# A change to a kernel

A Trainium2 kernel in Tile for eight cores. Each change is traced through the code before it is run; then its result is given, and at the end why.

## The inputs

From the reference program:

~~~python
kernel_name = 'mk_perceiver_d1_seqx_r4_b4b042'
~~~

The reference program's inputs, by name, type and shape, before any split over the cores:

~~~text
x: bfloat16 [4, 256, 256]
ctx_768: bfloat16 [4, 4096, 192]
L0_xattn_Wq: bfloat16 [256, 256]
L0_xattn_bq: bfloat16 [256]
L0_xattn_Wk: bfloat16 [192, 256]
L0_xattn_bk: bfloat16 [256]
L0_xattn_Wv: bfloat16 [192, 256]
L0_xattn_bv: bfloat16 [256]
L0_xattn_Wo: bfloat16 [256, 256]
L0_xattn_bo: bfloat16 [256]
L0_attn_Wq: bfloat16 [256, 256]
L0_attn_Wk: bfloat16 [256, 256]
L0_attn_Wv: bfloat16 [256, 256]
L0_attn_Wo: bfloat16 [256, 256]
L0_ffn_W1: bfloat16 [8, 256, 1024]
L0_ffn_b1: bfloat16 [8, 1024]
L0_ffn_W2: bfloat16 [8, 1024, 256]
L0_ffn_b2: bfloat16 [8, 256]
L0_ffn_Wr: bfloat16 [256, 8]
L0_ffn_br: bfloat16 [8]
~~~

## The kernel

This version passes the check below. Parts that the changes do not touch are left out, as marked.

~~~python
import numpy as np
import ml_dtypes
import concourse.bass as bass
import concourse.tile as tile
from concourse import mybir
from concourse.libnrt import PhysicalAddress, logical_to_physical_core_id
from concourse.kernels.custom_comms.operand import get_peer_info
BF = mybir.dt.bfloat16
F32 = mybir.dt.float32
AF = mybir.ActivationFunctionType
OP = mybir.AluOpType
AX = mybir.AxisListType
ds = bass.ds
N_CORES = 8
GROUPS = [list(range(N_CORES))]
def input_shard_spec():
    ab = ("core_a", "core_b")
    return {
        "x": (ab, None, None),
        "ctx_768": (ab, None, None),
        "L0_xattn_Wq": (None, "hbm"),
        "L0_xattn_bq": ("hbm",),
        "L0_xattn_Wk": (None, "hbm"),
        "L0_xattn_bk": ("hbm",),
        "L0_xattn_Wv": (None, "hbm"),
    }
def _tables():
    ch = np.arange(128)
    d = ch % 16
    inv = 1.0 / 10000.0 ** (np.arange(0, 16, 2, dtype=np.float64) / 16.0)
    f = inv[d % 8]
    sign = np.where(d < 8, -1.0, 1.0)
    rope = np.zeros((2, 128, 2, 2, 192), np.float32)
    perm = np.zeros((2, 128, 192), np.float32)
    for p in range(2):
        order = np.concatenate([p * 64 + np.arange(64), (1 - p) * 64 + np.arange(64)])
        for blk in range(2):
            pos = np.concatenate([order[:64], order]).astype(np.float64) + 128 * blk
            ang = f[:, None] * pos[None, :]
            rope[p, :, blk, 0] = np.cos(ang)
            rope[p, :, blk, 1] = np.sin(ang) * sign[:, None]
        perm[p, order, np.arange(128)] = 1.0
        perm[p, :, 128:] = order[:, None] <= order[None, :64]
    hm = np.zeros((128, 4), np.float32)
    hm[ch, (ch % 64) // 16] = 1.0
    ident = np.zeros((128, 384), np.float32)
    ident[:, :128] = np.eye(128)
    ident[:, 128:] = np.repeat(hm, 64, axis=1)
    return (rope.reshape(256, 2, 2, 192), perm.reshape(256, 192).astype(ml_dtypes.bfloat16),
            hm, ident.astype(ml_dtypes.bfloat16))
def _peer(arm, rank):
    base = arm.logical - arm.logical % N_CORES
    phys = logical_to_physical_core_id(base + rank, arm.node_id_4)
    dst = PhysicalAddress.from_phys(int(phys) % 128, node_id=arm.pa.node_id)
    return get_peer_info(arm.pa, dst)
def _after(tc, inst, other):
    tc.add_manual_dep(
        inst.ins, other.ins.name,
        mybir.DependencyInfo(mybir.DependencyClass.NoSync, mybir.DependencyReason.DATA), reason="engine order",
    )
def kernel(tc: tile.TileContext, ins: dict, outs: list) -> None:
# ... lines 62 to 69 left out
    W1, b1 = ins["L0_ffn_W1"], ins["L0_ffn_b1"]
    Wd, b2 = ins["L0_ffn_W2"], ins["L0_ffn_b2"]
    Wr, br = ins["L0_ffn_Wr"], ins["L0_ffn_br"]
    rope_np, perm_np, hmask_np, ident_np = _tables()
    t_rope = nc.inline_tensor(rope_np, "t_rope")
    t_perm = nc.inline_tensor(perm_np, "t_perm")
    t_hmask = nc.inline_tensor(hmask_np, "t_hmask")
    t_ident = nc.inline_tensor(ident_np, "t_ident")
    from contextlib import ExitStack
    with ExitStack() as es:
        cst = es.enter_context(tc.sbuf_pool(name="cst", bufs=1))
        wrk = es.enter_context(tc.sbuf_pool(name="wrk", bufs=2))
        ppool = es.enter_context(tc.sbuf_pool(name="ppool", bufs=3))
        psS = es.enter_context(tc.psum_pool(name="psS", bufs=2))
        psP = es.enter_context(tc.psum_pool(name="psP", bufs=2))
        psO = es.enter_context(tc.psum_pool(name="psO", bufs=1))
        nc.scalar.preload_act_table_set("natural_log_exp_and_others")
        x_sb = cst.tile([128, 2, 256], BF, name="x_sb")
        nc.sync.dma_start(out=x_sb[:, 0, :], in_=x[0, 0:128, :])
        sizes = [128, 128] + [256] * 7
        ctx_p = ctx[0, :, :].rearrange("(i two) d -> i (two d)", two=2)
        ctxT = []
        pos = 0
        def load_ctx():
            nonlocal pos
            n = sizes[len(ctxT)]
            t = cst.tile([128, 3, n], BF, name=f"ctxT{len(ctxT)}")
            nc.sync.dma_start_transpose(out=t[:], in_=ctx_p[pos : pos + n])
            pos += n
            ctxT.append(t)
        wkv = cst.tile([128, 2, 4, 128], BF, name="wkv")
        zt = cst.tile([128, 512], BF, name="zt")
# ... lines 102 to 104 left out
        mhalf = cst.tile([128, 8], F32, name="mhalf")
        nc.vector.memset(mhalf[:], -0.5)
        epsc = cst.tile([128, 1], F32, name="epsc")
        nc.vector.memset(epsc[:], 1e-5)
        ones = cst.tile([1, 128], BF, name="ones")
        nc.vector.memset(ones[:], 1.0)
        ecst = cst.tile([128, 8], F32, name="ecst")
        nc.vector.memset(ecst[:], float(np.e))
        def load_w(eng, j, W, piece):
            src, dst = {0: (W[0:128, :], wkv[:, j, 0, :]), 1: (W[128:192, :], wkv[0:64, j, 1, :]),
                        2: (W[0:64, :], wkv[64:128, j, 2, :]), 3: (W[64:192, :], wkv[:, j, 3, :])}[piece]
            eng.dma_start(out=dst, in_=src)
        bqr = cst.tile([1, 128], BF, name="bqr")
        nc.sync.dma_start(out=bqr[:], in_=bq.rearrange("(o c) -> o c", o=1))
        load_ctx()
        load_w(nc.sync, 0, Wk, 3)
        hmask = cst.tile([128, 4], F32, name="hmask")
        bkr = cst.tile([1, 128], BF, name="bkr")
        load_w(nc.gpsimd, 0, Wk, 0)
        load_w(nc.gpsimd, 0, Wk, 1)
        nc.gpsimd.dma_start(out=bkr[:], in_=bk.rearrange("(o c) -> o c", o=1))
        nc.gpsimd.dma_start(out=hmask[:], in_=t_hmask[:, :])
        load_w(nc.gpsimd, 0, Wk, 2)
        for i in range(4):
            load_w(nc.gpsimd, 1, Wv, i)
        nc.gpsimd.dma_start(out=x_sb[:, 1, :], in_=x[0, 128:256, :])
        warm2 = cst.tile([128, 8], F32, name="warm2")
        nc.gpsimd.tensor_tensor(out=warm2[:, 0:1], in0=ecst[:, 0:1], in1=mhalf[:, 0:1], op=OP.pow)
        apar = nc.scalar.partition_id() % 2
        perm = cst.tile([128, 192], BF, name="perm")
        nc.scalar.dma_start(out=perm[:], in_=t_perm[ds(apar * 128, 128), :])
        wq = cst.tile([128, 2, 128], BF, name="wq")
        nc.scalar.dma_start(out=wq[:], in_=Wq.rearrange("(t p) c -> p t c", p=128))
        load_ctx()
        ident = cst.tile([128, 384], BF, name="ident")
        idn = ident[:, 0:128]
# ... lines 141 to 144 left out
        par = pid % 2
        opar = 1 - par
        wo = cst.tile([128, 2, 256], BF, name="wo")
        nc.sync.dma_start(out=wo[:, 0, :], in_=Wo[ds(par * 128, 128), :])
        nc.sync.dma_start(out=wo[:, 1, :], in_=Wo[ds(opar * 128, 128), :])
        wt = {}
        for n in "qkvo":
            wt[n] = cst.tile([128, 2, 256], BF, name=f"w2{n}T")
            nc.sync.dma_start_transpose(out=wt[n][:], in_=W2[n][:, :])
        xo = cst.tile([128, 2, 256], BF, name="xo")
        for blk in range(2):
            nc.sync.dma_start(out=xo[0:64, blk, :], in_=x[0, ds(par * 64 + 128 * blk, 64), :])
            nc.sync.dma_start(out=xo[64:128, blk, :], in_=x[0, ds(opar * 64 + 128 * blk, 64), :])
        rope = cst.tile([128, 2, 2, 192], F32, name="rope")
        nc.sync.dma_start(out=rope[:], in_=t_rope[ds(par * 128, 128), :, :, :])
        stg = cst.tile([66, 128], BF, name="stg")
        nc.sync.dma_start(out=stg[0:64, :], in_=b1.rearrange("e (t p) -> (e t) p", p=128))
        nc.sync.dma_start(out=stg[64:65, :], in_=bv[ds(par * 128, 128)].rearrange("(o p) -> o p", o=1))
        nc.sync.dma_start(out=stg[65:66, :], in_=bv[ds(opar * 128, 128)].rearrange("(o p) -> o p", o=1))
        bor = cst.tile([1, 256], BF, name="bor")
        nc.sync.dma_start(out=bor[:], in_=bo.rearrange("(o c) -> o c", o=1))
        wr = cst.tile([128, 2, 8], BF, name="wr")
        nc.sync.dma_start(out=wr[:], in_=Wr.rearrange("(t p) e -> p t e", p=128))
        brr = cst.tile([1, 8], BF, name="brr")
        nc.sync.dma_start(out=brr[:], in_=br.rearrange("(o e) -> o e", o=1))
        b2s = cst.tile([8, 256], BF, name="b2s")
        nc.sync.dma_start(out=b2s[:], in_=b2[:, :])
        w1 = cst.tile([128, 8, 2, 1024], BF, name="w1")
        wd = cst.tile([128, 8, 8, 256], BF, name="wd")
        for e in range(8):
            nc.sync.dma_start(out=w1[:, e, :, :], in_=W1[e].rearrange("(t p) h -> p t h", p=128))
        def load_down():
            nc.vector.memset(wd[:, :, 0, 0:2], 0.0)
            for e in range(8):
                nc.sync.dma_start(out=wd[:, e, :, :], in_=Wd[e].rearrange("(t p) d -> p t d", p=128))
        def normalise(src, dst, P, pool_pow=True, mid=None):
            st = wrk.tile([128, 6], F32, name="ln_st")
            mv = wrk.tile([128, 2], F32, name="ln_mv")
            rs = wrk.tile([128, 1], F32, name="ln_rs")
            ve = wrk.tile([128, 1], F32, name="ln_ve")
            nc.vector.bn_stats(out=st[0:P, :], in_=src)
            nc.vector.bn_aggr(out=mv[0:P, :], in_=st[0:P, :])
            if pool_pow:
                nc.vector.tensor_scalar(out=ve[0:P], in0=mv[0:P, 1:2], scalar1=1e-5, scalar2=None, op0=OP.add)
                nc.gpsimd.tensor_tensor(out=rs[0:P], in0=ve[0:P], in1=mhalf[0:P, 0:1], op=OP.pow)
            else:
                nc.scalar.activation(out=ve[0:P], in_=mv[0:P, 1:2], func=AF.Ln, bias=epsc[0:P, :])
                nc.scalar.activation(out=rs[0:P], in_=ve[0:P], func=AF.Exp, scale=-0.5)
            if mid is not None:
                mid()
            nc.vector.tensor_scalar(
                out=dst, in0=src, scalar1=mv[0:P, 0:1], scalar2=rs[0:P, :], op0=OP.subtract, op1=OP.mult
            )
        qbd = [None, None]
        xns = [cst.tile([128, 256], BF, name=f"xn{blk}") for blk in range(2)]
        def queries_ln(blk):
            normalise(x_sb[:, blk, :], xns[blk][:], 128, pool_pow=(blk == 1))
        def queries(blk):
            xn = xns[blk]
            tp = psP.tile([128, 2, 128], F32, name="tpq", tag="pj")
            for t in range(2):
                nc.tensor.matmul(out=tp[:, t, :], lhsT=xn[:, t * 128 : (t + 1) * 128], rhs=perm[:, 0:128], start=True, stop=True)
            xnT = cst.tile([128, 2, 128], BF, name=f"xnT{blk}")
            nc.vector.tensor_copy(out=xnT[:], in_=tp[:])
            yield
            qp = psP.tile([128, 128], F32, name="qp", tag="pj")
            nc.tensor.matmul(out=qp[:], lhsT=bqr[:], rhs=ones[:], start=True, stop=False)
            for t in range(2):
                nc.tensor.matmul(out=qp[:], lhsT=wq[:, t, :], rhs=xnT[:, t, :], start=False, stop=(t == 1))
            qb = cst.tile([128, 4, 128], BF, name=f"qbd{blk}")
            nc.vector.tensor_tensor(
                out=qb[:], in0=qp[:].unsqueeze(1).to_broadcast([128, 4, 128]),
                in1=hmask[:].unsqueeze(2).to_broadcast([128, 4, 128]), op=OP.mult,
            )
            qbd[blk] = qb
            yield
        tiles = [(c, a) for c, n in enumerate(sizes) for a in range(n // 64)]
        first = [tiles.index((c, 0)) for c in range(len(sizes))]
        kT = [cst.tile([128, 2 * n], BF, name=f"kT{c}") for c, n in enumerate(sizes)]
        vAll = cst.tile([128, 32, 8, 17], BF, name="vAll")
        nc.vector.memset(vAll[:, :, :, 16:17], 1.0)
        bkc = cst.tile([128, 1], F32, name="bkc")
        def warm_up(n):
            wp = psS.tile([128, 1024], F32, name="wp", tag="s")
            for i in range(n):
                nc.tensor.matmul(out=wp[:, 0:512], lhsT=zt[:, 0:128], rhs=zt[:], start=True, stop=True)
        def key_bias():
            bp = psP.tile([128, 1], F32, name="bkp", tag="pj")
            nc.tensor.matmul(out=bp[:], lhsT=bkr[:], rhs=ones[:, 0:1], start=True, stop=True)
            nc.vector.tensor_copy(out=bkc[:], in_=bp[:])
        def keep_warm():
            for k in range(2):
                nc.tensor.matmul(
                    out=o_bank[k][:, 272:512], lhsT=zt[64 * k : 64 * k + 64, 0:128], rhs=zt[64 * k : 64 * k + 64, 0:240],
                    start=False, stop=False, skip_group_check=True,
                )
        def project_k(c, o):
            n = sizes[c]
            kp = psP.tile([128, 256], F32, name="kp", tag="pj")
            for i in range(2):
                nc.tensor.matmul(
                    out=kp[:, 0:n], lhsT=wkv[:, 0, 2 * o + i, :], rhs=ctxT[c][:, o + i, :], start=(i == 0), stop=(i == 1)
                )
            nc.vector.tensor_scalar(out=kT[c][:, o * n : (o + 1) * n], in0=kp[:, 0:n], scalar1=bkc[:], scalar2=None, op0=OP.add)
        def project_v(c, o):
            nh = sizes[c] // 128
            vp = psP.tile([128, 2, 128], F32, name="vp", tag="pj")
            for h in range(nh):
                for i in range(2):
                    nc.tensor.matmul(
                        out=vp[:, h, :], lhsT=ctxT[c][:, o + i, h * 128 : (h + 1) * 128], rhs=wkv[:, 1, 2 * o + i, :],
                        start=(i == 0), stop=(i == 1),
                    )
            f = first[c] + o * nh
            nc.vector.tensor_copy(out=vAll[:, f : f + nh, :, 0:16], in_=vp[:, 0:nh, :].rearrange("p a (h d) -> p a h d", d=16))
        o_bank = [psO.tile([128, 512], F32, name=f"o_ps{k}") for k in range(2)]
        o_ps = [t[:, 0:272].rearrange("p (b h d) -> p b h d", b=2, h=8) for t in o_bank]
        NU = 32
        s_t, p_t = {}, {}
        last_exp = [None]
        def scores(blk, u):
            c, a = tiles[u]
            s_t[blk, u] = psS.tile([128, 1024], F32, name="s", tag="s")
            for r in range(2):
                nc.tensor.matmul(
                    out=s_t[blk, u][:, r * 512 : (r + 1) * 512], lhsT=kT[c][64 * r : 64 * r + 64, a * 128 : (a + 1) * 128],
                    rhs=qbd[blk][64 * r : 64 * r + 64, :, :], start=True, stop=True,
                )
        def expo(blk, u):
            p = ppool.tile([128, 8, 128], BF, name="p", tag="p")
            p_t[blk, u] = p
            last_exp[0] = nc.scalar.activation(
                out=p[:].rearrange("p a b -> p (a b)"), in_=s_t[blk, u][:], func=AF.Exp, scale=0.25
            )
        def av(blk, u):
            for h in range(8):
                for kh in range(2):
                    nc.tensor.matmul(
                        out=o_ps[kh][:, blk, h, :], lhsT=p_t[blk, u][64 * kh : 64 * kh + 64, h, :],
                        rhs=vAll[64 * kh : 64 * kh + 64, u, h, :],
                        start=(u == 0 and h == 0), stop=(u == NU - 1 and h == 7), skip_group_check=True,
                    )
        xb = cst.tile([128, 2, 256], F32, name="xb")
        b1c = cst.tile([128, 8, 8], F32, name="b1c")
        wrot = {}
        def constants():
            for n in "qk":
                wrot[n] = cst.tile([128, 2, 256], BF, name=f"w2{n}R")
                s4 = wt[n][:].rearrange("p t (h a d) -> p (t h) a d", a=2, d=8)
                d4 = wrot[n][:].rearrange("p t (h a d) -> p (t h) a d", a=2, d=8)
                for a in range(2):
                    nc.vector.tensor_copy(out=d4[:, :, a, :], in_=s4[:, :, 1 - a, :])
            yield 1
            tp = psP.tile([128, 66], BF, name="tpb", tag="pj")
            nc.tensor.transpose(out=tp[:], in_=stg[:], identity=ident[0:66, 0:66])
            nc.vector.tensor_copy(out=b1c[:].rearrange("p a b -> p (a b)"), in_=tp[:, 0:64])
            bvr = cst.tile([128, 2, 128], BF, name="bvr")
            for t in range(2):
                nc.vector.tensor_copy(out=bvr[:, t, :], in_=tp[:, 64 + t : 65 + t].to_broadcast([128, 128]))
            yield 1
            bp = psP.tile([128, 256], F32, name="bp", tag="pj")
            for t in range(2):
                nc.tensor.matmul(out=bp[:], lhsT=bvr[:, t, :], rhs=wo[:, t, :], start=(t == 0), stop=False)
            nc.tensor.matmul(out=bp[:], lhsT=ones[:], rhs=bor[:], start=False, stop=True)
            for t in range(2):
                nc.vector.tensor_tensor(out=xb[:, t, :], in0=bp[:], in1=xo[:, t, :], op=OP.add)
        mids = {}
        x1, kk, v2, x2, xn3T, we2 = {}, {}, {}, {}, {}, {}
        def cross_out(blk):
            osb = wrk.tile([128, 8, 17], F32, name="osb")
            nc.vector.tensor_copy(out=osb[:], in_=o_ps[0][:, blk])
            nc.vector.tensor_tensor(out=osb[:], in0=osb[:], in1=o_ps[1][:, blk], op=OP.add)
            rec = wrk.tile([128, 8, 1], F32, name="rec")
            nc.vector.reciprocal(out=rec[:], in_=osb[:, :, 16:17])
            on = wrk.tile([128, 128], BF, name="on")
            nc.vector.tensor_tensor(
                out=on[:].rearrange("p (h d) -> p h d", d=16), in0=osb[:, :, 0:16],
                in1=rec[:].to_broadcast([128, 8, 16]), op=OP.mult,
            )
            yield 2
            tp = psP.tile([128, 128], BF, name="tpo", tag="pj")
            nc.tensor.transpose(out=tp[:], in_=on[:], identity=idn)
            onT = cst.tile([128, 128], BF, name=f"onT{blk}")
            onS = cst.tile([128, 2, 64], BF, name=f"onS{blk}")
            sw = tp[:].rearrange("p (a b) -> p a b", a=2)
            for a in range(2):
                nc.vector.tensor_copy(out=onS[:, a, :], in_=sw[:, 1 - a, :])
            nc.vector.tensor_copy(out=onT[:], in_=tp[:])
            orv = cst.tile([128, 128], BF, name=f"orv{blk}")
            with tc.collective(replica_groups=GROUPS, shared_outs=[orv[:]], sems=1, alternate_barrier_sems=True) as cc:
                (recv,) = cc.sems
                for arm in tc.SwitchCoreId([mybir.EngineType.Pool], n=128):
                    peer = _peer(arm, (arm.logical % N_CORES) ^ 1)
                    mask = peer.peer_dma_mask
                    cc.remote_dma(orv[:], onS[:].rearrange("p a b -> p (a b)"), remote_sem=recv, pid=peer.peer_pid,
                                  routing_id=peer.peer_routing_id, dma_engine_mask=mask)
                    cc.wait_inc(recv, bin(mask).count("1"), acquire=[orv[:]])
            yield 3
            yp = psP.tile([128, 256], F32, name="yp", tag="pj")
            nc.tensor.matmul(out=yp[:], lhsT=onT[:], rhs=wo[:, 0, :], start=True, stop=False)
            nc.tensor.matmul(out=yp[:], lhsT=orv[:], rhs=wo[:, 1, :], start=False, stop=True)
            x1[blk] = cst.tile([128, 256], F32, name=f"x1{blk}")
# ... lines 347 to 349 left out
        def self_attention(blk):
            xn2 = wrk.tile([128, 256], BF, name="xn2")
            normalise(x1[blk][:], xn2[:], 128, mid=mids.get(blk))
            yield 3
            tp = psP.tile([128, 2, 128], BF, name="tp2", tag="pj")
            for t in range(2):
                nc.tensor.transpose(out=tp[:, t, :], in_=xn2[:, t * 128 : (t + 1) * 128], identity=idn)
            xn2T = wrk.tile([128, 2, 128], BF, name="xn2T")
# ... lines 358 to 360 left out
            for a in range(2):
                ps = psP.tile([128, 2, 192], F32, name="qk", tag="pj")
# ... lines 363 to 368 left out
                rr = wrk.tile([128, 2, 192], BF, name=f"r{a}")
                nc.vector.tensor_tensor(out=rr[:], in0=ps[:], in1=rope[:, blk, a : a + 1, :].to_broadcast([128, 2, 192]), op=OP.mult)
                r.append(rr)
            qkr = cst.tile([128, 2, 192], BF, name=f"qkr{blk}")
            nc.vector.tensor_tensor(out=qkr[:], in0=r[0][:], in1=r[1][:], op=OP.add)
            kk[blk] = qkr
            q2 = wrk.tile([128, 2, 4, 64], BF, name="q2")
            hm = ident[:, 128:384].rearrange("p (s n) -> p s n", s=4)
            nc.vector.tensor_tensor(
                out=q2[:], in0=qkr[:, :, 0:64].unsqueeze(2).to_broadcast([128, 2, 4, 64]),
                in1=hm.unsqueeze(1).to_broadcast([128, 2, 4, 64]), op=OP.mult,
            )
            v = cst.tile([128, 16, 17], BF, name=f"v2{blk}")
            nc.gpsimd.memset(v[:, :, 16:17], 1.0)
            vp = psP.tile([128, 256], F32, name="vp2", tag="pj")
            for t in range(2):
                nc.tensor.matmul(out=vp[:], lhsT=xn2T[:, t, :], rhs=wt["v"][:, t, :], start=(t == 0), stop=(t == 1))
            nc.vector.tensor_copy(out=v[:, :, 0:16], in_=vp[:].rearrange("p (h d) -> p h d", d=16))
            v2[blk] = v
            yield 2
            p2 = {}
            for kb in range(blk, -1, -1):
                s2 = psS.tile([128, 2, 2, 256], F32, name="s2", tag="s")
                for rr in range(2):
                    for t in range(2):
                        nc.tensor.matmul(
                            out=s2[:, rr, t, :], lhsT=kk[kb][64 * rr : 64 * rr + 64, t, 64:192],
                            rhs=q2[64 * rr : 64 * rr + 64, t, :, :], start=True, stop=True,
                        )
                yield 1
                p = wrk.tile([128, 16, 64], BF, name="p2")
                last_exp[0] = nc.scalar.activation(
                    out=p[:].rearrange("p a b -> p (a b)"), in_=s2[:].rearrange("p a b c -> p (a b c)"), func=AF.Exp, scale=0.25
                )
                if kb == blk:
                    nc.vector.tensor_tensor(
                        out=p[:], in0=p[:], in1=perm[:, 128:192].unsqueeze(1).to_broadcast([128, 16, 64]), op=OP.mult
                    )
                p2[kb] = p
            yield 2
            o2 = psP.tile([64, 16, 17], F32, name="o2", tag="pj")
            n = 0
            for kb in range(blk + 1):
                for rr in range(2):
                    for t in range(2):
                        for s in range(4):
                            h = 8 * t + 4 * rr + s
                            nc.tensor.matmul(
                                out=o2[:, h, :], lhsT=p2[kb][:, rr * 8 + t * 4 + s, :], rhs=v2[kb][:, h, :],
                                start=(n == 0), stop=(n == 16 * (blk + 1) - 1), skip_group_check=True,
                            )
                            n += 1
            rec = wrk.tile([64, 16, 1], F32, name="rec2")
            nc.vector.reciprocal(out=rec[:], in_=o2[:, :, 16:17])
            on2 = wrk.tile([64, 256], BF, name="on2")
            nc.vector.tensor_tensor(
                out=on2[:].rearrange("p (h d) -> p h d", d=16), in0=o2[:, :, 0:16], in1=rec[:].to_broadcast([64, 16, 16]), op=OP.mult
            )
            yield 1
            tp = psP.tile([128, 2, 64], BF, name="tp3", tag="pj")
            for t in range(2):
                nc.tensor.transpose(out=tp[:, t, :], in_=on2[:, t * 128 : (t + 1) * 128], identity=ident[0:64, 0:64])
            on2T = wrk.tile([128, 2, 64], BF, name="on2T")
            nc.vector.tensor_copy(out=on2T[:], in_=tp[:])
            yield 1
            y2 = psP.tile([64, 256], F32, name="y2", tag="pj")
            for t in range(2):
                nc.tensor.matmul(out=y2[:], lhsT=on2T[:, t, :], rhs=wt["o"][:, t, :], start=(t == 0), stop=(t == 1))
            x2[blk] = cst.tile([64, 256], F32, name=f"x2{blk}")
            nc.vector.tensor_tensor(out=x2[blk][:], in0=y2[:], in1=x1[blk][0:64, :], op=OP.add)
        def route(blk):
            xn3 = wrk.tile([64, 256], BF, name="xn3")
# ... lines 441 to 444 left out
            tp = psP.tile([128, 2, 64], BF, name="tp4", tag="pj")
            for t in range(2):
                nc.tensor.transpose(out=tp[:, t, :], in_=xn3[:, t * 128 : (t + 1) * 128], identity=ident[0:64, 0:64])
            xt = cst.tile([128, 2, 128], BF, name=f"xn3T{blk}")
# ... lines 449 to 452 left out
            lg = psP.tile([128, 8], F32, name="lg", tag="pj")
# ... lines 454 to 456 left out
            lgs = wrk.tile([128, 8], F32, name="lgs")
            nc.vector.tensor_copy(out=lgs[:], in_=lg[:])
            top = wrk.tile([128, 8], F32, name="top")
            nc.vector.max(out=top[:], in_=lgs[:])
            dl = wrk.tile([128, 8], F32, name="dl")
            nc.vector.tensor_scalar(out=dl[:], in0=lgs[:], scalar1=top[:, 0:1], scalar2=None, op0=OP.subtract)
            ex = wrk.tile([128, 8], F32, name="ex")
            nc.gpsimd.tensor_tensor(out=ex[:], in0=ecst[:], in1=dl[:], op=OP.pow)
            mk = wrk.tile([128, 8], F32, name="mk")
# ... lines 466 to 468 left out
            sm = wrk.tile([128, 1], F32, name="sm")
            nc.vector.reduce_sum(out=sm[:], in_=ex[:], axis=AX.X)
            rsm = wrk.tile([128, 1], F32, name="rsm")
            nc.vector.reciprocal(out=rsm[:], in_=sm[:])
            w2 = cst.tile([128, 4], F32, name=f"we2{blk}")
# ... lines 474 to 480 left out
            web = wrk.tile([64, 8], BF, name="web")
            nc.vector.tensor_scalar(out=web[:], in0=ex[0:64, :], scalar1=rsm[0:64, :], scalar2=None, op0=OP.mult)
            yield 1
            wTp = psP.tile([8, 64], BF, name="wTp", tag="pj")
            nc.tensor.transpose(out=wTp[:], in_=web[:], identity=ident[0:64, 0:64])
            wT = wrk.tile([8, 64], BF, name="wT")
            nc.vector.tensor_copy(out=wT[:], in_=wTp[:])
            yield 1
            yb = psP.tile([64, 256], F32, name="yb", tag="pj")
            nc.tensor.matmul(out=yb[:], lhsT=wT[:], rhs=b2s[:], start=True, stop=True)
            nc.vector.tensor_tensor(out=x2[blk][:], in0=yb[:], in1=x2[blk][:], op=OP.add)
        hb = {}
        def up_mm(blk, e, hp):
            for j in range(8):
                for t in range(2):
                    nc.tensor.matmul(
                        out=hp[:, j, :], lhsT=w1[:, e, t, j * 128 : (j + 1) * 128], rhs=xn3T[blk][:, t, 0:64],
                        start=(t == 0), stop=(t == 1),
                    )
        def up_a():
            for i in range(4):
                hb[0, i] = cst.tile([128, 2, 8, 64], BF, name=f"hb{i}")
                for a in range(2):
                    yield 1
                    hp = psP.tile([128, 8, 64], F32, name="hp1", tag="pj")
                    up_mm(0, 2 * i + a, hp)
                    nc.vector.tensor_tensor(
                        out=hb[0, i][:, a], in0=hp[:], in1=b1c[:, 2 * i + a, :].unsqueeze(2).to_broadcast([128, 8, 64]), op=OP.add
                    )
        def up_b(i):
            hp = psS.tile([128, 2, 8, 64], F32, name="hp", tag="s")
            for a in range(2):
                up_mm(1, 2 * i + a, hp[:, a])
            hb[1, i] = cst.tile([128, 2, 8, 64], BF, name=f"hbb{i}")
            nc.vector.tensor_tensor(
                out=hb[1, i][:].rearrange("p a j n -> p (a j) n"), in0=hp[:].rearrange("p a j n -> p (a j) n"),
                in1=b1c[:, 2 * i : 2 * i + 2, :].rearrange("p a j -> p (a j)").unsqueeze(2).to_broadcast([128, 16, 64]), op=OP.add,
            )
        acc, hgs = {}, {}
        def gelu(blk, i):
            hg = cst.tile([128, 2, 8, 64], BF, name=f"hg{blk}{i}")
            nc.scalar.activation(
                out=hg[:].rearrange("p a j n -> p (a j n)"), in_=hb[blk, i][:].rearrange("p a j n -> p (a j n)"), func=AF.Gelu
            )
            hgs[blk, i] = hg
        yo_t = {}
        def down_mm(blk, i):
            hg = hgs[blk, i]
            if blk == 0:
                yo = psO.tile([128, 256], F32, name=f"o_ps{i % 2}", tag=f"o_ps{i % 2}")
            else:
                yo = psP.tile([128, 256], F32, name="yo", tag="pj")
            yo_t[blk, i] = yo
            for j in range(8):
                for a in range(2):
                    nc.tensor.matmul(
                        out=yo[64 * a : 64 * a + 64, :], lhsT=hg[:, a, j, :], rhs=wd[:, 2 * i + a, j, :], start=(j == 0), stop=(j == 7)
                    )
        def down_acc(blk, i):
            yo = yo_t[blk, i]
            if i == 0:
                acc[blk] = cst.tile([128, 256], F32, name=f"acc{blk}")
                nc.vector.tensor_scalar(out=acc[blk][:], in0=yo[:], scalar1=we2[blk][:, 0:1], scalar2=None, op0=OP.mult)
            else:
                nc.vector.scalar_tensor_tensor(
                    out=acc[blk][:], in0=yo[:], scalar=we2[blk][:, i : i + 1], in1=acc[blk][:], op0=OP.mult, op1=OP.add
                )
            if i == 2:
                nc.vector.tensor_tensor(out=acc[blk][0:64, :], in0=acc[blk][0:64, :], in1=x2[blk][:], op=OP.add)
        def down_both(blk, i):
            down_mm(blk, i)
            down_acc(blk, i)
        gath = [cst.tile([128, 4, 256], BF, name=f"gath{b}") for b in range(2)]
        def gather(blk):
            g = gath[blk]
            hi = wrk.tile([64, 256], F32, name="hi")
# ... lines 557 to 578 left out
        def chain(blk):
            yield from cross_out(blk)
            yield from self_attention(blk)
            yield from route(blk)
        with tc.manual_schedule(engines={mybir.EngineType.PE, mybir.EngineType.Activation, mybir.EngineType.DVE}):
# ... lines 584 to 588 left out
            project_k(0, 0)
            next(q0)
            warm_up(2)
            project_k(0, 1)
# ... lines 593 to 597 left out
            todo = {0: [(project_v, 1, 0), (project_v, 1, 1)]}
            for c in range(2, len(sizes)):
                for i, (f, o) in enumerate(((project_k, 0), (project_k, 1), (project_v, 0), (project_v, 1))):
                    todo.setdefault(first[c] - 3 + i, []).append((f, c, o))
            prep = constants()
            for u in range(NU):
                if u + 1 < NU:
                    scores(0, u + 1)
                expo(0, u)
                for f, c, o in todo.get(u, ()):
                    f(c, o)
                if u > 0:
                    av(0, u - 1)
                if u == 16:
                    queries_ln(1)
                if u in (29, 30):
                    next(q1)
                if u in (23, 25):
                    nc.vector.memset(gath[(u - 23) // 2][:], 0.0)
            scores(1, 0)
            av(0, NU - 1)
            def tail_a():
                g = chain(0)
                for n in range(12):
                    yield next(g)
                for n, w in enumerate(up_a()):
                    if n in (1, 4, 5, 6):
                        next(g, None)
                    yield w
                assert next(g, None) is None
            ga, wait, live = tail_a(), 0, True
            def step():
                nonlocal wait, live
                wait -= 1
                while live and wait <= 0:
                    try:
                        wait = next(ga)
                    except StopIteration:
                        live = False
# ... lines 637 to 648 left out
            def ln2_mid():
                down_mm(0, 1)
                down_acc(0, 1)
# ... lines 652 to 687 left out
~~~

## The check

Each version is built for the chip and then run in the instruction-level simulator with its race detector on. The run must end, and the outputs must be finite and agree with the reference within bounds. A version can fail by a data race, a semaphore race, a deadlock, NaN or inf, wrong values, a read of memory that it has not written, or a refusal by the build. The simulator fills memory that was never written with NaN and refuses most reads of bytes that still belong to an earlier tile. Tile gives a tile its slot at its first write; tiles of one tag take their slots in the order in which the code first writes them, while other ready work may be reordered; a deadlock over slots is found when the kernel is built.

## Change 1, to the kernel above

~~~diff
--- before.py
+++ after.py
@@ -31,6 +31,7 @@
     f = inv[d % 8]
     sign = np.where(d < 8, -1.0, 1.0)
     rope = np.zeros((2, 128, 2, 2, 192), np.float32)
+    cmt = np.zeros((2, 128, 128), np.float32)
     perm = np.zeros((2, 128, 192), np.float32)
     for p in range(2):
         order = np.concatenate([p * 64 + np.arange(64), (1 - p) * 64 + np.arange(64)])
@@ -41,13 +42,16 @@
             rope[p, :, blk, 1] = np.sin(ang) * sign[:, None]
         perm[p, order, np.arange(128)] = 1.0
         perm[p, :, 128:] = order[:, None] <= order[None, :64]
+        cmt[p, :64] = np.where(order[None, :] <= order[:64, None], 0.0, -1e30)
     hm = np.zeros((128, 4), np.float32)
     hm[ch, (ch % 64) // 16] = 1.0
+    hm8 = np.zeros((128, 8), np.float32)
+    hm8[ch, ch // 16] = 1.0
     ident = np.zeros((128, 384), np.float32)
     ident[:, :128] = np.eye(128)
     ident[:, 128:] = np.repeat(hm, 64, axis=1)
     return (rope.reshape(256, 2, 2, 192), perm.reshape(256, 192).astype(ml_dtypes.bfloat16),
-            hm, ident.astype(ml_dtypes.bfloat16))
+            np.concatenate([hm, hm8], axis=1), ident.astype(ml_dtypes.bfloat16), cmt.reshape(256, 128))
 def _peer(arm, rank):
     base = arm.logical - arm.logical % N_CORES
     phys = logical_to_physical_core_id(base + rank, arm.node_id_4)
@@ -70,11 +74,12 @@
     W1, b1 = ins["L0_ffn_W1"], ins["L0_ffn_b1"]
     Wd, b2 = ins["L0_ffn_W2"], ins["L0_ffn_b2"]
     Wr, br = ins["L0_ffn_Wr"], ins["L0_ffn_br"]
-    rope_np, perm_np, hmask_np, ident_np = _tables()
+    rope_np, perm_np, hmask_np, ident_np, cmt_np = _tables()
     t_rope = nc.inline_tensor(rope_np, "t_rope")
     t_perm = nc.inline_tensor(perm_np, "t_perm")
     t_hmask = nc.inline_tensor(hmask_np, "t_hmask")
     t_ident = nc.inline_tensor(ident_np, "t_ident")
+    t_cmt = nc.inline_tensor(cmt_np, "t_cmt")
     from contextlib import ExitStack
     with ExitStack() as es:
         cst = es.enter_context(tc.sbuf_pool(name="cst", bufs=1))
@@ -118,7 +123,7 @@
         nc.sync.dma_start(out=bqr[:], in_=bq.rearrange("(o c) -> o c", o=1))
         load_ctx()
         load_w(nc.sync, 0, Wk, 3)
-        hmask = cst.tile([128, 4], F32, name="hmask")
+        hmask = cst.tile([128, 12], F32, name="hmask")
         bkr = cst.tile([1, 128], BF, name="bkr")
         load_w(nc.gpsimd, 0, Wk, 0)
         load_w(nc.gpsimd, 0, Wk, 1)
@@ -157,6 +162,8 @@
             nc.sync.dma_start(out=xo[64:128, blk, :], in_=x[0, ds(opar * 64 + 128 * blk, 64), :])
         rope = cst.tile([128, 2, 2, 192], F32, name="rope")
         nc.sync.dma_start(out=rope[:], in_=t_rope[ds(par * 128, 128), :, :, :])
+        cmt = cst.tile([64, 128], F32, name="cmt")
+        nc.sync.dma_start(out=cmt[:], in_=t_cmt[ds(par * 128, 64), :])
         stg = cst.tile([66, 128], BF, name="stg")
         nc.sync.dma_start(out=stg[0:64, :], in_=b1.rearrange("e (t p) -> (e t) p", p=128))
         nc.sync.dma_start(out=stg[64:65, :], in_=bv[ds(par * 128, 128)].rearrange("(o p) -> o p", o=1))
@@ -196,6 +203,13 @@
                 out=dst, in0=src, scalar1=mv[0:P, 0:1], scalar2=rs[0:P, :], op0=OP.subtract, op1=OP.mult
             )
         qbd = [None, None]
+        aq = [None, None]
+        late = []
+        kmx = cst.tile([128, 2 * len(sizes)], F32, name="kmx")
+        allones = cst.tile([128, 128], BF, name="allones")
+        nc.vector.memset(allones[:], 1.0)
+        onslow = cst.tile([128, 128], BF, name="onslow")
+        nc.vector.memset(onslow[:], 0.0)
         xns = [cst.tile([128, 256], BF, name=f"xn{blk}") for blk in range(2)]
         def queries_ln(blk):
             normalise(x_sb[:, blk, :], xns[blk][:], 128, pool_pow=(blk == 1))
@@ -214,9 +228,13 @@
             qb = cst.tile([128, 4, 128], BF, name=f"qbd{blk}")
             nc.vector.tensor_tensor(
                 out=qb[:], in0=qp[:].unsqueeze(1).to_broadcast([128, 4, 128]),
-                in1=hmask[:].unsqueeze(2).to_broadcast([128, 4, 128]), op=OP.mult,
+                in1=hmask[:, 0:4].unsqueeze(2).to_broadcast([128, 4, 128]), op=OP.mult,
             )
             qbd[blk] = qb
+            aq[blk] = cst.tile([128, 128], BF, name=f"aq{blk}")
+            late.append(lambda: nc.vector.reduce_max(
+                out=aq[blk][:], in_=qb[:].rearrange("p s q -> p q s"), axis=AX.X, apply_absolute_value=True
+            ))
             yield
         tiles = [(c, a) for c, n in enumerate(sizes) for a in range(n // 64)]
         first = [tiles.index((c, 0)) for c in range(len(sizes))]
@@ -246,6 +264,9 @@
                     out=kp[:, 0:n], lhsT=wkv[:, 0, 2 * o + i, :], rhs=ctxT[c][:, o + i, :], start=(i == 0), stop=(i == 1)
                 )
             nc.vector.tensor_scalar(out=kT[c][:, o * n : (o + 1) * n], in0=kp[:, 0:n], scalar1=bkc[:], scalar2=None, op0=OP.add)
+            late.append(lambda: nc.vector.reduce_max(
+                out=kmx[:, 2 * c + o : 2 * c + o + 1], in_=kT[c][:, o * n : (o + 1) * n], axis=AX.X, apply_absolute_value=True
+            ))
         def project_v(c, o):
             nh = sizes[c] // 128
             vp = psP.tile([128, 2, 128], F32, name="vp", tag="pj")
@@ -284,6 +305,143 @@
                         rhs=vAll[64 * kh : 64 * kh + 64, u, h, :],
                         start=(u == 0 and h == 0), stop=(u == NU - 1 and h == 7), skip_group_check=True,
                     )
+        LIMIT = 60.0
+        SCALE = 0.25
+        def raise_flag(ok, P, n, name):
+            fp = psP.tile([128, 16], F32, name="fp", tag="pj")
+            nc.tensor.matmul(out=fp[0:P, 0:n], lhsT=allones[0:P, 0:P], rhs=ok, start=True, stop=True)
+            cnt = wrk.tile([128, 1], F32, name="cnt")
+            nc.vector.reduce_sum(out=cnt[0:P], in_=fp[0:P, 0:n], axis=AX.X)
+            flag = cst.tile([128, 1], mybir.dt.int32, name=name)
+            nc.vector.tensor_scalar(out=flag[0:P], in0=cnt[0:P], scalar1=P * n - 0.5, scalar2=None, op0=OP.is_lt)
+            return flag
+        cross_flag = [None]
+        def cross_guard():
+            kmax = wrk.tile([128, 1], F32, name="kmax")
+            nc.vector.reduce_max(out=kmax[:], in_=kmx[:], axis=AX.X)
+            w8 = wrk.tile([128, 8], BF, name="w8")
+            nc.vector.tensor_scalar(out=w8[:], in0=hmask[:, 4:12], scalar1=kmax[:], scalar2=None, op0=OP.mult)
+            yield 1
+            bd = psP.tile([128, 2, 8], F32, name="bd", tag="pj")
+            for blk in range(2):
+                nc.tensor.matmul(out=bd[:, blk, :], lhsT=aq[blk][:], rhs=w8[:], start=True, stop=True)
+            ok = wrk.tile([128, 2, 8], BF, name="ok")
+            nc.vector.tensor_scalar(out=ok[:], in0=bd[:], scalar1=LIMIT / SCALE, scalar2=None, op0=OP.is_le)
+            yield 1
+            cross_flag[0] = raise_flag(ok[:].rearrange("p b h -> p (b h)"), 128, 16, "cross_flag")
+            yield 1
+        def load_flag(flag):
+            return nc.values_load(
+                flag[0:1, 0:1], engines=(mybir.EngineType.PE, mybir.EngineType.Activation, mybir.EngineType.DVE), min_val=0, max_val=1
+            )
+        def cross_slow(blk, dst):
+            nck = len(sizes)
+            clip = 10000.0 / SCALE
+            for h in range(8):
+                r, sl = divmod(h, 4)
+                ql = qbd[blk][64 * r : 64 * r + 64, sl, :]
+                mx = wrk.tile([128, nck], F32, name="sl_mx")
+                for c, n in enumerate(sizes):
+                    sp = psP.tile([128, 512], F32, name="sl_s", tag="pj")
+                    nc.tensor.matmul(out=sp[:, 0 : 2 * n], lhsT=ql, rhs=kT[c][64 * r : 64 * r + 64, :], start=True, stop=True)
+                    nc.vector.reduce_max(out=mx[:, c : c + 1], in_=sp[:, 0 : 2 * n], axis=AX.X)
+                m = wrk.tile([128, 1], F32, name="sl_m")
+                nc.vector.reduce_max(out=m[:], in_=mx[:], axis=AX.X)
+                nc.vector.tensor_scalar(out=m[:], in0=m[:], scalar1=clip, scalar2=-clip, op0=OP.min, op1=OP.max)
+                nc.vector.tensor_scalar(out=m[:], in0=m[:], scalar1=-SCALE, scalar2=None, op0=OP.mult)
+                op = psP.tile([128, 17], F32, name="sl_o", tag="pj")
+                for c, n in enumerate(sizes):
+                    sp = psP.tile([128, 512], F32, name="sl_s", tag="pj")
+                    nc.tensor.matmul(out=sp[:, 0 : 2 * n], lhsT=ql, rhs=kT[c][64 * r : 64 * r + 64, :], start=True, stop=True)
+                    sc = wrk.tile([128, 512], F32, name="sl_c")
+                    nc.vector.tensor_scalar(
+                        out=sc[:, 0 : 2 * n], in0=sp[:, 0 : 2 * n], scalar1=clip, scalar2=-clip, op0=OP.min, op1=OP.max
+                    )
+                    pr = wrk.tile([128, 512], BF, name="sl_p")
+                    nc.scalar.activation(out=pr[:, 0 : 2 * n], in_=sc[:, 0 : 2 * n], func=AF.Exp, scale=SCALE, bias=m[:])
+                    tp = psP.tile([128, 4, 128], BF, name="sl_t", tag="pj")
+                    for a in range(n // 64):
+                        nc.tensor.transpose(out=tp[:, a, :], in_=pr[:, a * 128 : (a + 1) * 128], identity=idn)
+                    pt = wrk.tile([128, 4, 128], BF, name="sl_pt")
+                    nc.vector.tensor_copy(out=pt[:, 0 : n // 64, :], in_=tp[:, 0 : n // 64, :])
+                    for a in range(n // 64):
+                        f = first[c] + a
+                        nc.tensor.matmul(
+                            out=op[:, 0:17], lhsT=pt[:, a, :], rhs=vAll[:, f, h, :], start=(f == 0), stop=(f == NU - 1)
+                        )
+                rec = wrk.tile([128, 1], F32, name="sl_r")
+                nc.vector.reciprocal(out=rec[:], in_=op[:, 16:17])
+                nc.vector.tensor_scalar(
+                    out=dst[:, 16 * h : 16 * h + 16], in0=op[:, 0:16], scalar1=rec[:], scalar2=None, op0=OP.mult
+                )
+        kmax2 = cst.tile([128, 2, 2], F32, name="kmax2")
+        def self_guard(blk):
+            qkr = kk[blk]
+            nc.vector.reduce_max(out=kmax2[:, :, blk], in_=qkr[:, :, 64:192], axis=AX.X, apply_absolute_value=True)
+            km = wrk.tile([128, 2], F32, name="km")
+            nc.vector.reduce_max(out=km[:], in_=kmax2[:, :, 0 : blk + 1], axis=AX.X)
+            aq2 = wrk.tile([128, 2, 64], BF, name="aq2")
+            nc.vector.scalar_tensor_tensor(
+                out=aq2[:], in0=qkr[:, :, 0:64], scalar=-1.0, in1=qkr[:, :, 0:64], op0=OP.mult, op1=OP.max
+            )
+            w8 = wrk.tile([128, 2, 8], BF, name="w82")
+            for t in range(2):
+                nc.vector.tensor_scalar(out=w8[:, t], in0=hmask[:, 4:12], scalar1=km[:, t : t + 1], scalar2=None, op0=OP.mult)
+            yield 1
+            bd = psP.tile([64, 2, 8], F32, name="bd2", tag="pj")
+            for t in range(2):
+                nc.tensor.matmul(out=bd[:, t, :], lhsT=aq2[:, t, :], rhs=w8[:, t, :], start=True, stop=True)
+            ok = wrk.tile([64, 2, 8], BF, name="ok2")
+            nc.vector.tensor_scalar(out=ok[:], in0=bd[:], scalar1=LIMIT / SCALE, scalar2=None, op0=OP.is_le)
+            self_ok[blk] = ok
+            yield 1
+            self_flag[blk] = raise_flag(ok[:].rearrange("p t h -> p (t h)"), 64, 16, f"self_flag{blk}")
+        self_ok, self_flag = {}, {}
+        def self_slow(blk, q2, o2):
+            nb = blk + 1
+            for t in range(2):
+                for rr in range(2):
+                    rows = slice(64 * rr, 64 * rr + 64)
+                    sb = wrk.tile([64, 4, 2, 128], F32, name="ss_s")
+                    for kb in range(nb):
+                        sp = psP.tile([64, 4, 128], F32, name="ss_p", tag="pj")
+                        for sl in range(4):
+                            nc.tensor.matmul(
+                                out=sp[:, sl, :], lhsT=q2[rows, t, sl, :], rhs=kk[kb][rows, t, 64:192], start=True, stop=True
+                            )
+                        if kb == blk:
+                            nc.vector.tensor_tensor(
+                                out=sb[:, :, kb, :], in0=sp[:], in1=cmt[:].unsqueeze(1).to_broadcast([64, 4, 128]), op=OP.add
+                            )
+                        else:
+                            nc.vector.tensor_copy(out=sb[:, :, kb, :], in_=sp[:])
+                    m = wrk.tile([64, 4], F32, name="ss_m")
+                    m2 = wrk.tile([64, 4, 2], F32, name="ss_m2")
+                    for kb in range(nb):
+                        nc.vector.reduce_max(out=m2[:, :, kb], in_=sb[:, :, kb, :], axis=AX.X)
+                    nc.vector.reduce_max(out=m[:], in_=m2[:, :, 0:nb], axis=AX.X)
+                    nc.vector.tensor_scalar(out=m[:], in0=m[:], scalar1=-SCALE, scalar2=None, op0=OP.mult)
+                    pr = wrk.tile([64, 4, 2, 128], BF, name="ss_e")
+                    for sl in range(4):
+                        nc.scalar.activation(
+                            out=pr[:, sl, 0:nb, :], in_=sb[:, sl, 0:nb, :], func=AF.Exp, scale=SCALE, bias=m[:, sl : sl + 1]
+                        )
+                    op = psP.tile([64, 4, 17], F32, name="ss_o", tag="pj")
+                    pts = []
+                    for kb in range(nb):
+                        tp = psP.tile([128, 4, 64], BF, name="ss_t", tag="pj")
+                        for sl in range(4):
+                            nc.tensor.transpose(out=tp[:, sl, :], in_=pr[:, sl, kb, :], identity=ident[0:64, 0:64])
+                        pt = wrk.tile([128, 4, 64], BF, name="ss_pt")
+                        nc.vector.tensor_copy(out=pt[:], in_=tp[:])
+                        pts.append(pt)
+                    h = 8 * t + 4 * rr
+                    for sl in range(4):
+                        for kb in range(nb):
+                            nc.tensor.matmul(
+                                out=op[:, sl, :], lhsT=pts[kb][:, sl, :], rhs=v2[kb][:, h + sl, :], start=(kb == 0), stop=(kb == nb - 1)
+                            )
+                    nc.vector.tensor_copy(out=o2[:, h : h + 4, :], in_=op[:])
         xb = cst.tile([128, 2, 256], F32, name="xb")
         b1c = cst.tile([128, 8, 8], F32, name="b1c")
         wrot = {}
@@ -322,6 +480,12 @@
                 in1=rec[:].to_broadcast([128, 8, 16]), op=OP.mult,
             )
             yield 2
+            if blk == 0:
+                with tc.If(load_flag(cross_flag[0]) != 0, preferred_fallthrough_block=False):
+                    cross_slow(0, on)
+                    cross_slow(1, onslow)
+            else:
+                nc.vector.copy_predicated(out=on[:], mask=cross_flag[0][:].to_broadcast([128, 128]), data=onslow[:])
             tp = psP.tile([128, 128], BF, name="tpo", tag="pj")
             nc.tensor.transpose(out=tp[:], in_=on[:], identity=idn)
             onT = cst.tile([128, 128], BF, name=f"onT{blk}")
@@ -387,6 +551,7 @@
             v2[blk] = v
             yield 2
             p2 = {}
+            guard = self_guard(blk)
             for kb in range(blk, -1, -1):
                 s2 = psS.tile([128, 2, 2, 256], F32, name="s2", tag="s")
                 for rr in range(2):
@@ -405,7 +570,12 @@
                         out=p[:], in0=p[:], in1=perm[:, 128:192].unsqueeze(1).to_broadcast([128, 16, 64]), op=OP.mult
                     )
                 p2[kb] = p
+            next(guard)
             yield 2
+            next(guard)
+            if blk == 0:
+                yield 1
+            next(guard, None)
             o2 = psP.tile([64, 16, 17], F32, name="o2", tag="pj")
             n = 0
             for kb in range(blk + 1):
@@ -418,6 +588,11 @@
                                 start=(n == 0), stop=(n == 16 * (blk + 1) - 1), skip_group_check=True,
                             )
                             n += 1
+            os2 = wrk.tile([64, 16, 17], F32, name="os2")
+            nc.vector.tensor_copy(out=os2[:], in_=o2[:])
+            with tc.If(load_flag(self_flag[blk]) != 0, preferred_fallthrough_block=False):
+                self_slow(blk, q2, os2)
+            o2 = os2
             rec = wrk.tile([64, 16, 1], F32, name="rec2")
             nc.vector.reciprocal(out=rec[:], in_=o2[:, :, 16:17])
             on2 = wrk.tile([64, 256], BF, name="on2")
@@ -499,7 +674,7 @@
                     )
         def up_a():
             for i in range(4):
-                hb[0, i] = cst.tile([128, 2, 8, 64], BF, name=f"hb{i}")
+                hb[0, i] = cst.tile([128, 2, 8, 64], BF, name=f"hb{i}", tag=f"hb{i}")
                 for a in range(2):
                     yield 1
                     hp = psP.tile([128, 8, 64], F32, name="hp1", tag="pj")
@@ -511,14 +686,14 @@
             hp = psS.tile([128, 2, 8, 64], F32, name="hp", tag="s")
             for a in range(2):
                 up_mm(1, 2 * i + a, hp[:, a])
-            hb[1, i] = cst.tile([128, 2, 8, 64], BF, name=f"hbb{i}")
+            hb[1, i] = cst.tile([128, 2, 8, 64], BF, name=f"hbb{i}", tag=f"hb{i}")
             nc.vector.tensor_tensor(
                 out=hb[1, i][:].rearrange("p a j n -> p (a j) n"), in0=hp[:].rearrange("p a j n -> p (a j) n"),
                 in1=b1c[:, 2 * i : 2 * i + 2, :].rearrange("p a j -> p (a j)").unsqueeze(2).to_broadcast([128, 16, 64]), op=OP.add,
             )
         acc, hgs = {}, {}
         def gelu(blk, i):
-            hg = cst.tile([128, 2, 8, 64], BF, name=f"hg{blk}{i}")
+            hg = cst.tile([128, 2, 8, 64], BF, name=f"hg{blk}{i}", tag=f"hg{i}")
             nc.scalar.activation(
                 out=hg[:].rearrange("p a j n -> p (a j n)"), in_=hb[blk, i][:].rearrange("p a j n -> p (a j n)"), func=AF.Gelu
             )
@@ -600,6 +775,7 @@
                 for i, (f, o) in enumerate(((project_k, 0), (project_k, 1), (project_v, 0), (project_v, 1))):
                     todo.setdefault(first[c] - 3 + i, []).append((f, c, o))
             prep = constants()
+            guard = cross_guard()
             for u in range(NU):
                 if u + 1 < NU:
                     scores(0, u + 1)
@@ -608,17 +784,22 @@
                     f(c, o)
                 if u > 0:
                     av(0, u - 1)
+                if u % 2 == 1:
+                    while late:
+                        late.pop(0)()
                 if u == 16:
                     queries_ln(1)
-                if u in (29, 30):
+                if u in (24, 26):
                     next(q1)
+                if u >= 29:
+                    next(guard)
                 if u in (23, 25):
                     nc.vector.memset(gath[(u - 23) // 2][:], 0.0)
             scores(1, 0)
             av(0, NU - 1)
             def tail_a():
                 g = chain(0)
-                for n in range(12):
+                for n in range(13):
                     yield next(g)
                 for n, w in enumerate(up_a()):
                     if n in (1, 4, 5, 6):
~~~

### Trace

1. Hunks in order.
- `_tables`: adds `cmt` (2,128,128) and `hm8`; `hmask` data becomes [128,12].
- `t_cmt` is inlined; the `hmask` tile becomes [128,12]; the `cmt` tile [64,128] is loaded by sync.
- New cst tiles: `kmx` [128,18], `allones`, `onslow`, `aq0/1`; a `late` list of lambdas is added.
- `queries` slices `hmask[:, 0:4]`; `project_k` appends a reduction.
- Guards, `raise_flag`, `cross_slow` and `self_slow` all take PSUM from tag "pj".
- `cross_out` and `self_attention` gain `tc.If` blocks; o2 is copied to `os2`.
- `hb`/`hbb` share tag `hb{i}`; `hg` shares tag `hg{i}`.
- In the loop, `late` drains on odd u, q1 moves to 24/26, guard steps run at 29..31, and `range(12)` becomes 13.

2. Tables. `cmt[p, :64]` receives a (64,128) array. The flat tensor is 256x128, and `ds(par * 128, 64)` reads the 64 written rows. Rows are queries `order[:64]` and columns are keys in `order`, the order of `kk[..., 64:192]` (rope positions are `order[:64]` then `order`). The `hmask` DMA is 12 columns on both sides. The only printed old use is now sliced to four. Consistent.

3. Do the `late` lambdas bind the wrong loop values? `c`, `o`, `blk` and `qb` are arguments or locals of one call or generator, so each closure has its own. Correct.

4. Is every `kmx` column written before `kmax` reads it? `sizes` has 9 entries: first = 0,2,4,8,...,28. For c=2, `first[c]-3` is 1, so K runs at u=1 and 2. For c=8, K runs at u=25 and 26. The drains at u=25 and 27 take those. `project_k(0,0)` and `(0,1)` precede the loop. c=1's calls must be among lines 593-597, since scores for tiles 2 and 3 read `kT[1]`. Column 2c+o reaches 17 of 18. The guard starts at u=29. `queries(1)` steps at 24 and 26, after `queries_ln(1)` at 16; its lambda drains at 27, so `aq[1]` exists at u=30 when `bd` reads it. `queries(0)` had made `qbd[0]` before the scores. Covered.

5. Guard steps: `cross_guard` has three yields and is stepped at u=29, 30, 31; the third sets `cross_flag[0]` before its yield. `cross_out(0)` comes after the loop, so the flag exists. `self_guard`: the first next ends after `w8`, the second after `ok`, the third falls through `raise_flag` and ends, absorbed by `next(guard, None)`. `self_flag` is assigned before `load_flag(self_flag[blk])`. The dictionaries are created below the function but before its first call.

6. Flag arithmetic: the ones matrix gives a per-column count of ok rows; the reduced sum is at most P*16, that is 2048 or 1024. The comparison with P*n-0.5 gives 1 only when something failed. Every partition gets the same value, so `flag[0:1]` and the [128,1] broadcast mask agree. For P=64 only rows 0:64 of `fp`, `cnt` and `flag` are touched. `kmax2[:, :, 0]` is written by block 0 and column 1 by block 1; slice `0:blk+1` never reads ahead.

7. Tail count: for blk 0 one extra `yield 1` is added, and `range(13)` takes one extra step. The later `next(g, None)` calls at n in (1,4,5,6) therefore meet the same remaining yields, and the assert sees an exhausted generator. Block 1 has no extra yield.

8. Does "pj" with two slots deadlock in `cross_slow`? `op` is created early but gets a slot at its first matmul. c=0: sp takes A, tp takes B, op takes A once the clip has read sp. c=1: sp takes B after `pt` was copied; tp then needs B, free after the clip; op accumulates in A. The middle and last chunks repeat this, and `rec` and the scale read release A. Two slots suffice.
In `self_slow`, the tps are copied out to `pts` (at most two, bufs=2) before `op` is first written, and the PSUM o2 was already copied to `os2`. In the guards, `bd` is read by the DVE before `fp` needs more space. No cycle.

9. PSUM: psS 2 slots x 2 banks, psP 2, psO 2 make 8 banks. `sl_s` is 512*4=2048 B; `ss_p` is 4*128*4=2048 B. One bank each, so no growth. The Trainium skill's PSUM page says start flags clear bits across the bank without clearing data; in `ss_o` each sl finishes its kb pair before the next start, so no open sum is lost. `sl_o` is alone in its bank through its accumulation.

10. Operands: PSUM matmul outputs are F32 and transposes BF into BF tiles. Gpsimd gains no PSUM access. DVE instructions take at most one PSUM tensor. `reduce_max` to BF is a maximum, not a sum; the one new `reduce_sum` is F32. `copy_predicated` has an int32 mask with BF data; the Trainium skill does not state a dtype rule for that mask. Its data, `onslow`, was memset, so an untaken branch still leaves finite bytes.

11. Values in the slow paths: head 4r+sl uses rows 64r and slot sl, like `scores`; `f = first[c] + a` matches the u used by `av`. Chunk maxima fill all nine `mx` columns. In `self_slow`, h=8t+4rr+sl matches the fast path, and -1e30 scaled by 0.25 stays finite in F32 and gives exp 0. A taken branch gives the same softmax; an untaken one leaves `on` and `os2` alone.

12. Are the branches executed by every engine that has work in them? `load_flag` names PE, Activation and DVE; both slow bodies use only these. Their outputs `on`, `onslow` and `os2` are Tile tiles, so later readers get dependencies. The collective starts after the If.

13. Shared tags: can `hb[1,i]` overwrite `hb[0,i]` before `gelu(0,i)`? Tile makes the first write wait for the old tile's readers. `ln2_mid` calls `down_mm(0,1)`, so gelu(0,1) must already have been emitted by then. The order of the other i against `up_b` and `gelu(1,i)` is in left-out lines 652-687. No cycle is visible.

14. Space: sharing returns 4*2048 twice, 16 KiB. New wrk tags in pairs: `ss_s` 8 KiB, `ss_e`, `sl_c` 4 KiB each, `sl_p`, `sl_pt`, `os2` about 2 KiB each, `ss_pt` 1 KiB, plus small ones and about 2 KiB of cst. Net growth is near 10 KiB. The largest printed constants (w1 and wd 32 KiB each, ctxT 12, kT 8, vAll 8.5) leave ample room below 208 KiB.

15. Weighing: nothing printed fails. The riskiest access is `kmax` over `kmx`, closed by `if u % 2 == 1` draining at 27 before `if u >= 29`. The remaining doubt is builder treatment of the branches and mask, and the hidden tail order behind the shared tags. The forecast is a pass.

Verdict before the run: it passes the check (chance of passing: 71 in 100).

### Result

The version passed the check.

## Why change 1 passed

A near version deadlocked:

~~~text
concourse.bass_interp.DeadlockException: Deadlock detected!
Tile sl_o_1305 (needed by I-1272, BassTileConditionalBlock from kernel.py::480) is waiting for a slot of tag 's' of pool 'psS' (bufs=2); only 1 of that tag's slots is held (by s_1233), but this control-flow block can't start until as many are free as its body uses.
If the tiles on a line above must be live at the same time, raise bufs= for their tag or give some of them another tag.
Core 0, ins I-4170, InstMatmult from kernel.py::486 deadlocked waiting for instruction I-1634, InstTensorScalarPtr from kernel.py::372 to complete in instruction I-4170
[cut]
~~~

From that version to this one (the hunks that bear on the fault; 4 others are left out):

~~~diff
--- before.py
+++ after.py
@@ -348,5 +350,5 @@
                 nc.vector.tensor_scalar(out=m[:], in0=m[:], scalar1=clip, scalar2=-clip, op0=OP.min, op1=OP.max)
                 nc.vector.tensor_scalar(out=m[:], in0=m[:], scalar1=-SCALE, scalar2=None, op0=OP.mult)
-                op = psS.tile([128, 1024], F32, name="sl_o", tag="s")
+                op = psP.tile([128, 17], F32, name="sl_o", tag="pj")
                 for c, n in enumerate(sizes):
                     sp = psP.tile([128, 512], F32, name="sl_s", tag="pj")
@@ -423,5 +427,5 @@
                             out=pr[:, sl, 0:nb, :], in_=sb[:, sl, 0:nb, :], func=AF.Exp, scale=SCALE, bias=m[:, sl : sl + 1]
                         )
-                    op = psS.tile([64, 4, 17], F32, name="ss_o", tag="s")
+                    op = psP.tile([64, 4, 17], F32, name="ss_o", tag="pj")
                     pts = []
                     for kb in range(nb):
~~~

The weak place is the two conditional blocks. By the message, a control-flow block "can't start until as many are free as its body uses", so at entry a block needs as many free slots of each tag as the new tiles of its body use. The wait is found at the build, before any flag has a value.

In the near version `sl_o` came from `psS`, tag "s", two slots. One was held by `s`, and the one left was not enough: the body writes a new `sl_o` for each head, so by the message it counts both slots. The holder is likely the tile of `scores(1, 3)`, emitted before the block, which block 1's `expo` reads only later. The block at `cross_slow` waited for a slot whose release likely lay behind it in the fixed engine order.

Here `op = psP.tile([128, 17], F32, name="sl_o", tag="pj")` moves the accumulator, and `ss_o` moves likewise, so neither body touches "s". In "pj" the printed earlier users, such as `fp` in `raise_flag`, are read by the DVE before the block and need nothing after it. `self_attention` copies `o2` into `os2` before its If, which frees that "pj" slot too.

Inside the bodies two slots suffice: `sl_o` holds one while `sl_s` and `sl_t` alternate in the other, each read out before the next. The four other hunks are not printed; the comparison sets them apart from those that bear on the fault.

On a chip. No chip run of this version is shown, and a pass in the simulator leaves that open.

The trace in hindsight. Step 8 decided it: it walked "pj" through both slow bodies and noted that o2 was copied to `os2` first. It did not test entry to the block, where the near version failed, nor say why tag "s" must stay out.

Step 8's "sp takes A, tp takes B, op takes A" holds with A and B read as names for the two slots. The nine `sl_s` tiles of the maximum pass come first, and each is read out by its `reduce_max`.

Step 4 places c=1's calls in left-out lines, and step 13's order rests on left-out lines too. Step 14's total is an estimate.

The pass settles the build's acceptance of the branches, the mask and the shared tags. The taken slow arms are not shown to have run.

To carry over. When a Tile change adds an If whose body allocates tiles, check for each tag in that body that enough slots are free at the block's entry, counting tiles whose last reader is ordered after the block.
